# Layer-1 spectral path unified across both pairs (mode pairing, inverse transform along H, weight and DRAM staging), with query projection at half width

A Trainium2 kernel in Tile, reviewed for correctness before it was run.

## The reference

~~~python
import numpy as np
import jax
import jax.numpy as jnp
def _softmax(x, axis=-1):
    return jax.nn.softmax(x, axis=axis)
def _gelu(x):
    return jax.nn.gelu(x, approximate=True)
def _silu(x):
    return jax.nn.silu(x)
def _sigmoid(x):
    return jax.nn.sigmoid(x)
def _layernorm(x, axis=-1, eps=1e-5):
    m = jnp.mean(x, axis=axis, keepdims=True)
    v = jnp.var(x, axis=axis, keepdims=True)
    return (x - m) / jnp.sqrt(v + eps)
def _scatter_add(tgt, idx, src, axis=0):
    return tgt.at[idx].add(src)
def _segment_sum(src, seg, n):
    return jax.ops.segment_sum(src, seg, n)
kernel_name = 'mk_conv_preact_d2_conv_nchw64_e1c7c7'
def setup_inputs(seed: int = 0):
    np.random.seed(seed)
    _w = jnp.asarray
    def _rec_inputs():
        import jax
        import jax.numpy as jnp
        _gk = jax.random.key(seed)
        x = -0.0006537 + 1.001 * jax.random.normal(jax.random.fold_in(_gk, 1), (4, 64, 96, 96), jnp.float32)
        return x
    x = _rec_inputs()
    def _L0_conv_setup():
        import jax, jax.numpy as jnp
        import numpy as np
        key = jax.random.key(seed)
        ks = jax.random.split(key, 10)
        B, C, H, W = (4, 64, 96, 96)
        C8 = C // 8
        R = C // 16
        s = 0.05
        return {'x': jax.random.normal(ks[0], (B, C, H, W), dtype=jnp.float32), 'wq': jax.random.normal(ks[1], (C8, C), dtype=jnp.float32) * s, 'bq': jnp.zeros((C8,), dtype=jnp.float32), 'wk': jax.random.normal(ks[2], (C8, C), dtype=jnp.float32) * s, 'bk': jnp.zeros((C8,), dtype=jnp.float32), 'wv': jax.random.normal(ks[3], (C, C), dtype=jnp.float32) * s, 'bv': jnp.zeros((C,), dtype=jnp.float32), 'ca_w1': jax.random.normal(ks[4], (R, C), dtype=jnp.float32) * s, 'ca_w2': jax.random.normal(ks[5], (C, R), dtype=jnp.float32) * s}
    _L0_conv_all = _L0_conv_setup()
    _L0_conv_in = {k: v for k, v in _L0_conv_all.items() if k in ('wq', 'bq', 'wk', 'bk', 'wv', 'bv', 'ca_w1', 'ca_w2', )}
    del _L0_conv_all
    def _L1_conv_setup():
        import jax, jax.numpy as jnp
        import numpy as np
        key = jax.random.key(seed)
        ks = jax.random.split(key, 5)
        B, C_in, C_out, H, W, k = (16, 64, 64, 256, 256, 16)
        scale = 1.0 / (C_in * C_out)
        return {'u': jax.random.normal(ks[0], (B, C_in, H, W), dtype=jnp.float32), 'W_pos_re': scale * jax.random.normal(ks[1], (C_in, C_out, k, k), dtype=jnp.float32), 'W_pos_im': scale * jax.random.normal(ks[2], (C_in, C_out, k, k), dtype=jnp.float32), 'W_neg_re': scale * jax.random.normal(ks[3], (C_in, C_out, k, k), dtype=jnp.float32), 'W_neg_im': scale * jax.random.normal(ks[4], (C_in, C_out, k, k), dtype=jnp.float32)}
    _L1_conv_all = _L1_conv_setup()
    _L1_conv_in = {k: v for k, v in _L1_conv_all.items() if k in ('W_pos_re', 'W_pos_im', 'W_neg_re', 'W_neg_im', )}
    del _L1_conv_all
    return {
        "x": x,
        "L0_conv_wq": _L0_conv_in["wq"],
        "L0_conv_bq": _L0_conv_in["bq"],
        "L0_conv_wk": _L0_conv_in["wk"],
        "L0_conv_bk": _L0_conv_in["bk"],
        "L0_conv_wv": _L0_conv_in["wv"],
        "L0_conv_bv": _L0_conv_in["bv"],
        "L0_conv_ca_w1": _L0_conv_in["ca_w1"],
        "L0_conv_ca_w2": _L0_conv_in["ca_w2"],
        "L1_conv_W_pos_re": _L1_conv_in["W_pos_re"],
        "L1_conv_W_pos_im": _L1_conv_in["W_pos_im"],
        "L1_conv_W_neg_re": _L1_conv_in["W_neg_re"],
        "L1_conv_W_neg_im": _L1_conv_in["W_neg_im"],
    }
def reference(x, L0_conv_wq, L0_conv_bq, L0_conv_wk, L0_conv_bk, L0_conv_wv, L0_conv_bv, L0_conv_ca_w1, L0_conv_ca_w2, L1_conv_W_pos_re, L1_conv_W_pos_im, L1_conv_W_neg_re, L1_conv_W_neg_im):
    import jax
    import jax.numpy as jnp
    def _L0_conv_ref(x, wq, bq, wk, bk, wv, bv, ca_w1, ca_w2):
        import jax, jax.numpy as jnp
        import numpy as np
        B, C, H, W = x.shape
        N = H * W
        q = jnp.einsum('bchw,oc->bohw', x, wq) + bq[None, :, None, None]
        k = jnp.einsum('bchw,oc->bohw', x, wk) + bk[None, :, None, None]
        v = jnp.einsum('bchw,oc->bohw', x, wv) + bv[None, :, None, None]
        Q = q.reshape(B, -1, N)
        K = k.reshape(B, -1, N)
        V = v.reshape(B, C, N)
        energy = jnp.einsum('bcn,bcm->bnm', Q, K)
        att = jax.nn.sigmoid(energy)
        out = jnp.einsum('bcm,bnm->bcn', V, att).reshape(B, C, H, W)
        out = out + x
        avg = out.mean(axis=(2, 3))
        mx = out.max(axis=(2, 3))
        def mlp(f):
            h = jax.nn.relu(jnp.einsum('bc,rc->br', f, ca_w1))
            return jnp.einsum('br,cr->bc', h, ca_w2)
        scale = jax.nn.sigmoid(mlp(avg) + mlp(mx))
        return out * scale[:, :, None, None]
    def _L1_conv_ref(u, W_pos_re, W_pos_im, W_neg_re, W_neg_im):
        import jax, jax.numpy as jnp
        import numpy as np
        B, C_in, H, W = u.shape
        C_out = W_pos_re.shape[1]
        k = W_pos_re.shape[2]
        W_half = W // 2 + 1
        k_h = min(k, H // 2)
        k_w = min(k, W_half)
        R_pos = (W_pos_re + 1j * W_pos_im)[:, :, :k_h, :k_w]
        R_neg = (W_neg_re + 1j * W_neg_im)[:, :, :k_h, :k_w]
        u_hat = jnp.fft.rfft2(u, norm='ortho')
        top = jnp.einsum('bchw,cohw->bohw', u_hat[:, :, :k_h, :k_w], R_pos)
        bot = jnp.einsum('bchw,cohw->bohw', u_hat[:, :, H - k_h:, :k_w], R_neg)
        v_hat = jnp.zeros((B, C_out, H, W_half), dtype=u_hat.dtype)
        v_hat = v_hat.at[:, :, :k_h, :k_w].set(top)
        v_hat = v_hat.at[:, :, H - k_h:, :k_w].set(bot)
        return jnp.fft.irfft2(v_hat, s=(H, W), norm='ortho')
    def _gn(v, G=32, eps=1e-5):
        B_, C_, H_, W_ = v.shape
        g = v.reshape(B_, G, C_ // G, H_, W_)
        m = jnp.mean(g, axis=(2, 3, 4), keepdims=True)
        s = jnp.var(g, axis=(2, 3, 4), keepdims=True)
        return ((g - m) / jnp.sqrt(s + eps)).reshape(v.shape)
    def _ln_c(v, eps=1e-6):
        m = jnp.mean(v, axis=1, keepdims=True)
        s = jnp.var(v, axis=1, keepdims=True)
        return (v - m) / jnp.sqrt(s + eps)
    def _ln_t(v, eps=1e-5):
        m = jnp.mean(v, axis=-1, keepdims=True)
        s = jnp.var(v, axis=-1, keepdims=True)
        return (v - m) / jnp.sqrt(s + eps)
    def _to_tokens(v):
        B_, C_, H_, W_ = v.shape
        return v.reshape(B_, C_, H_ * W_).transpose(0, 2, 1)
    def _from_tokens(t, like):
        B_, C_, H_, W_ = like.shape
        return t.transpose(0, 2, 1).reshape(B_, C_, H_, W_)
    x = x + _L0_conv_ref(_gn(x), L0_conv_wq, L0_conv_bq, L0_conv_wk, L0_conv_bk, L0_conv_wv, L0_conv_bv, L0_conv_ca_w1, L0_conv_ca_w2)
    x = x + _L1_conv_ref(_gn(x), L1_conv_W_pos_re, L1_conv_W_pos_im, L1_conv_W_neg_re, L1_conv_W_neg_im)
    return x
~~~

## The kernel before

This version passed the check below.

~~~python
from contextlib import ExitStack
import concourse.bass as bass
import concourse.tile as tile
from concourse import mybir
from concourse._compat import with_exitstack
F32 = mybir.dt.float32
F32R = mybir.dt.float32r
AF = mybir.ActivationFunctionType
ALU = mybir.AluOpType
AX = mybir.AxisListType
PSUM = bass.MemoryType.PSUM
P = 128
B, C, H, W = 4, 64, 96, 96
N = H * W
NPAIR = B // 2
C8 = C // 8
R = C // 16
KW = 16
KH = 32
NB = 512
NBLK = N // NB
NCH = N // P
BURST = 6
PART = 3
BURSTS = 2 * NCH // BURST
U = KH * KW * 6
UPAD = 26
STRIP = 8 * W
NSTRIP = N // STRIP
GN_EPS = 1e-5
FIRST = {"wq": P, "wk": P, "wv": P, "pav": P, "bq": 1, "bk": 1, "low": 2, "nhalf": 1, "bv": P}
SECOND = {"w1": 2 * R, "w2": P, "ident": P, "fw": 2 * KW, "fh": 4 * KH, "gh": H, "gw": 4 * W}
PLACE, _at = {}, 0
for _name, _n in {**FIRST, **SECOND}.items():
    PLACE[_name] = slice(_at, _at + _n)
    _at += _n
NCONST = _at
NFIRST = sum(FIRST.values())
@with_exitstack
def tile_kernel(ctx: ExitStack, tc: tile.TileContext, x, cst, spec, out):
    nc = tc.nc
    xf = x.rearrange("b c h w -> (b c) (h w)")
    outf = out.rearrange("b c h w -> (b c) (h w)")
    const = ctx.enter_context(tc.tile_pool(name="const", bufs=1))
    xpool = ctx.enter_context(tc.tile_pool(name="xpool", bufs=1))
    small = ctx.enter_context(tc.tile_pool(name="small", bufs=2))
    work = ctx.enter_context(tc.tile_pool(name="work", bufs=1))
    dram = ctx.enter_context(tc.tile_pool(name="dram", bufs=1, space=bass.MemoryType.DRAM))
    cs = const.tile([P, NCONST], F32, tag="cs", name="cs")
    nc.scalar.dma_start(cs[:, :NFIRST], cst[:, :NFIRST])
    xs = []
    for p in range(NPAIR):
        xt = xpool.tile([P, N], F32, tag=f"x{p}", name=f"x{p}")
        for s in range(9):
            cols = bass.ts(s, N // 9)
            queue = nc.scalar if p == 0 and s % 3 == 1 else nc.sync
            queue.dma_start(xt[:, cols], xf[bass.ts(p, P), cols])
        xs.append(xt)
    nc.scalar.dma_start(cs[:, NFIRST:], cst[:, NFIRST:])
    def named(name, rows=P):
        return cs[:rows, PLACE[name]]
    pav, nhalf, low_sb, ident = named("pav"), named("nhalf"), named("low"), named("ident")
    turn = [0]
    def evacuate(dst, src):
        turn[0] ^= 1
        if turn[0]:
            nc.vector.tensor_copy(dst, src)
        else:
            nc.scalar.copy(dst, src)
    def group_stats(stats, bank, name):
        mv = small.tile([P, 2], F32, tag="mv", name=f"mv_{name}")
        mr = small.tile([P, 2], F32, tag=f"mr_{name}", name=f"mr_{name}")
        t = small.tile([P, 1], F32, tag="t", name=f"t_{name}")
        def first():
            nc.vector.bn_aggr(mv, stats.rearrange("p s k -> p (s k)"))
        def second():
            pm = bank(f"pm_{name}")
            nc.tensor.matmul(pm[:, 0:1], pav, mv[:, 0:1], start=True, stop=True)
            nc.vector.tensor_copy(mr[:, 0:1], pm[:, 0:1])
            d = small.tile([P, 1], F32, tag="d", name=f"d_{name}")
            nc.vector.tensor_tensor(d, mv[:, 0:1], mr[:, 0:1], ALU.subtract)
            nc.vector.scalar_tensor_tensor(t, d, d, mv[:, 1:2], ALU.mult, ALU.add)
        def third():
            pv = bank(f"pv_{name}")
            nc.tensor.matmul(pv[:, 0:1], pav, t, start=True, stop=True)
            ve = small.tile([P, 1], F32, tag="ve", name=f"ve_{name}")
            nc.vector.tensor_scalar(ve, pv[:, 0:1], GN_EPS, None, ALU.add)
            nc.gpsimd.tensor_tensor(mr[:, 1:2], ve, nhalf, ALU.pow)
        return mr, [first, second, third]
    def normalize(dst, src, mr):
        nc.vector.tensor_scalar(dst, src, mr[:, 0:1], mr[:, 1:2], ALU.subtract, ALU.mult)
    class Layer1:
        def __init__(self, p, gate, bank, move, queues, weight_queue):
            self.p, self.gate, self.bank, self.move = p, gate, bank, move
            self.queues, self.weight_queue = queues, weight_queue
            self.stats = small.tile([P, 2 * NSTRIP, 6], F32, tag="stats1", name=f"stats1_{p}")
            self.xts, self.moved, self.move_rows = {}, [], None
            self.ad = dram.tile([H, 2 * KW, P], F32, tag=f"ad{p}", name=f"ad_{p}")
            self.ah = None
            self.vt = None
            self.vd = dram.tile([6, KH, KW * C], F32, tag=f"vd{p}", name=f"vd_{p}")
            self.outs = {}
        def result(self, s, old, load=True):
            p, cols = self.p, bass.ts(s, STRIP)
            if load:
                nc.sync.dma_start(old, xf[bass.ts(p, P), cols])
            nc.vector.scalar_tensor_tensor(xs[p][:, cols], xs[p][:, cols], self.gate, old,
                                           ALU.mult, ALU.add)
            if load:
                self.measure(s)
        def measure(self, s):
            for i in (2 * s, 2 * s + 1):
                nc.vector.bn_stats(self.stats[:, i, :], xs[self.p][:, bass.ts(i, STRIP // 2)])
        def stats_steps(self):
            p = self.p
            mr, steps = group_stats(self.stats, self.bank, f"l1_{p}")
            self.rs = small.tile([P, 3, 2], F32, tag="rs", name=f"rs_{p}")
            def spread():
                pr = self.bank(f"pr_{p}")
                for b in range(2):
                    for part in range(2):
                        nc.tensor.matmul(pr[bass.ts(part, C), bass.ts(b, 2)],
                                         ident[:, bass.ts(b, C)], mr, start=True, stop=True)
                v = pr[:, :4].rearrange("q (b t) -> q t b", t=2)
                m = small.tile([P, 2], F32, tag="m", name=f"m_{p}")
                nc.vector.tensor_scalar(m, v[:, 0, :], float(-H), None, ALU.mult)
                nc.vector.tensor_copy(self.rs[:, 0, :], v[:, 1, :])
                nc.vector.tensor_scalar(self.rs[:, 1, :], v[:, 1, :], -1.0, None, ALU.mult)
                nc.vector.tensor_tensor(self.rs[:, 2, :], m, self.rs[:, 0, :], ALU.mult)
            return steps + [spread]
        def transposes(self, r):
            pt = self.bank(f"pt_{self.p}_{r}")
            for i in range(4):
                nc.tensor.transpose(pt[:W, bass.ts(i, P)], xs[self.p][:, bass.ts(4 * r + i, W)],
                                    ident)
            self.xts[r] = work.tile([W, NB], F32, tag="xT", bufs=5, name=f"xT_{self.p}_{r}")
            if self.move_rows is None:
                self.move(self.xts[r], pt[:W, :])
            elif r < 8:
                self.move_rows(self.xts[r], pt[:W, :])
            else:
                with tc.issue_after(self.moved[r // 4 - 2].ins):
                    self.move_rows(self.xts[r], pt[:W, :])
        def along_w(self, m):
            pa = self.bank(f"pa_{self.p}_{m}")
            for g in range(4):
                nc.tensor.matmul(pa[bass.ts(g, 2 * KW), :], named("fw", W), self.xts[4 * m + g],
                                 start=True, stop=True)
            ae = work.tile([P, NB], F32, tag="ae", bufs=2, name=f"ae_{self.p}_{m}")
            self.moved.append((self.move_rows or self.move)(ae, pa))
            if self.ah is None:
                self.ah = work.tile([P, 2 * KW * P], F32, tag="ah", name=f"ah_{self.p}")
            for g in range(4):
                self.queues[0].dma_start(
                    self.ad[16 * m + 4 * g:16 * m + 4 * g + 4].rearrange("i k c -> k i c"),
                    ae[bass.ts(g, 2 * KW), :].rearrange("k (i c) -> k i c", c=P))
            rows = bass.ts(m, 16)
            self.queues[0].dma_start(self.ah[rows, :], self.ad[rows].rearrange("h k c -> h (k c)"))
        def along_h(self, i):
            b, half = i // 2, i % 2
            ah = self.ah.rearrange("h (s k b c) -> h s k b c", k=KW, b=2, c=C)
            u = self.ut[:, :U].rearrange("q (h k s b) -> q h k s b", k=KW, s=3, b=2)
            if i == 0:
                nc.vector.memset(self.ut[:, U:], 0.0)
            pu = self.bank(f"pu_{self.p}_{i}")
            fh = named("fh", H)
            for k in range(KW // 2):
                for s in range(2):
                    for part in range(2):
                        first = KH * (2 - s - part)
                        nc.tensor.matmul(pu[bass.ts(part, C), bass.ts(k, 2 * KH)],
                                         ah[:H, s, half * (KW // 2) + k, b, :],
                                         fh[:, first:first + 2 * KH],
                                         start=(s == 0), stop=(s == 1))
            v = pu.rearrange("q (k s h) -> q k s h", s=2, h=KH)
            ks = bass.ts(half, KW // 2)
            nc.vector.tensor_scalar(u[:, :, ks, 1:3, b].rearrange("q h k s -> q k s h"), v,
                                    self.rs[:, 0, b:b + 1], None, ALU.mult)
            nc.vector.tensor_scalar(u[:, :, ks, 0, b].rearrange("q h k -> q k h"),
                                    v[:, :, 1, :], self.rs[:, 1, b:b + 1], None, ALU.mult)
        def constant_mode(self):
            for rows, slot, op in ((slice(0, C), 1, ALU.add), (slice(C, P), 2, ALU.add),
                                   (slice(C, P), 0, ALU.subtract)):
                at = self.ut[rows, 2 * slot:2 * slot + 2]
                nc.vector.tensor_tensor(at, at, self.rs[rows, 2, :], op)
        def weights(self, q):
            for g in range(4):
                self.weight_queue.dma_start(self.wts[4 * q + g], spec[4 * q + g])
        def mix(self, q, half):
            if self.vt is None:
                self.vt = work.tile([P, 2, KW, C], F32, tag="ah", name=f"vt_{self.p}")
            pv = self.bank(f"pv_{self.p}_{q}_{half}")
            for k in range(KW // 4):
                kw = half * (KW // 2) + 2 * k
                for g in range(4):
                    at = ((4 * q + g) * KW + kw) * 6
                    nc.tensor.matmul(pv[bass.ts(g, 32), bass.ts(k, 2 * C)],
                                     self.ut[:, at:at + 32],
                                     self.wts[4 * q + g][:, kw * C:(kw + 2) * C],
                                     start=True, stop=True)
            vm = self.vms[q]
            self.move(vm[:, bass.ts(half, NB)], pv)
            if half == 0:
                return
            blocks = vm.rearrange("q (t k o) -> q t k o", k=2, o=C)
            for g in range(4):
                for k in range(2):
                    first = 32 * g + 6 * k
                    self.queues[k].dma_start(
                        self.vd[:, 4 * q + g, :].rearrange(
                            "r (t k o) -> r t k o", k=2, o=C)[:, :, k, :],
                        blocks[first:first + 6, :, k, :])
            if q % 4 == 3:
                rows = slice(4 * q - 12, 4 * q + 4)
                vd = self.vd.rearrange("(s b) h m -> b h s m", b=2)
                for b in range(2):
                    for part in range(2):
                        to = 64 * b + 32 * part
                        self.queues[0].dma_start(
                            self.vt[to + rows.start:to + rows.stop, :, :, :].rearrange(
                                "h e k o -> h e (k o)"),
                            vd[b, rows, 1 - part:3 - part, :])
        def back_h(self, which):
            HQ = H // 4
            pz = [self.bank(f"pz_{self.p}_{b}_{m}") for b, m in which]
            for i in range(16):
                for j in range(4):
                    for n, (b, m) in enumerate(which):
                        rows = bass.ts(b, 2 * KH)
                        nc.tensor.matmul(
                            pz[n][bass.ts(j, 2 * KW), bass.ts(i, HQ)],
                            self.vt[rows, :, :, 16 * m + i].rearrange("q e k -> q (e k)"),
                            cs[rows, PLACE["gh"]][:, bass.ts(j, HQ)], start=True, stop=True)
            for n, (b, m) in enumerate(which):
                at = C * b + 16 * m
                self.move(self.z[:, :, at:at + 16].rearrange("q h m -> q m h"),
                          pz[n][:, :16 * HQ].rearrange("q (m h) -> q m h", h=HQ))
        def back_h_wide(self, i):
            b, e, half = i // 4, i // 2 % 2, i % 2
            rows, ks = bass.ts(b, 2 * KH), bass.ts(half, KW // 2)
            pz = self.bank(f"pz_{self.p}_{i}")
            nc.tensor.matmul(pz[:H, :], cs[rows, PLACE["gh"]],
                             self.vt[rows, e, ks, :].rearrange("q k o -> q (k o)"),
                             start=True, stop=True)
            zt = work.tile([P, NB], F32, tag="ae", bufs=2, name=f"zt_{self.p}_{i}")
            self.move(zt[:H, :], pz[:H, :])
            if i == 0:
                self.zd = dram.tile([H, 2, 2 * KW, C], F32, tag="zd", name=f"zd_{self.p}")
            first = e * KW + half * (KW // 2)
            nc.sync.dma_start(self.zd[:, b, first:first + KW // 2, :],
                              zt[:H, :].rearrange("h (k o) -> h k o", o=C))
            if i % 4 == 3:
                for j in range(4):
                    nc.sync.dma_start(
                        self.z[bass.ts(j, 2 * KW), :, bass.ts(b, C)],
                        self.zd[bass.ts(j, H // 4), b, :, :].rearrange("h k o -> k h o"))
        def back_w(self, i, x1d):
            s = i // 2
            cols = bass.ts(s, STRIP)
            if i % 2 == 0:
                self.old = work.tile([P, STRIP], F32, tag="old", bufs=2, name=f"x1_{self.p}_{s}")
                nc.sync.dma_start(self.old, x1d[:, cols])
            py = self.bank(f"py_{self.p}_{i}")
            nc.tensor.matmul(py[:, :4 * W], self.z[:, i, :], named("gw"), start=True, stop=True)
            o = self.old[:, bass.ts(i % 2, 4 * W)]
            nc.vector.tensor_tensor(o, py[:, :4 * W], o, ALU.add)
            if i % 2:
                nc.sync.dma_start(outf[bass.ts(self.p, P), cols], self.old)
    with tc.tile_pool(name="kv", bufs=1) as kvp, \
            tc.tile_pool(name="q", bufs=2) as qp, \
            tc.tile_pool(name="att", bufs=2) as attp, \
            tc.tile_pool(name="ps_s", bufs=1, space=PSUM) as ps_s, \
            tc.tile_pool(name="ps_a", bufs=2, space=PSUM) as ps_a:
        eb = [ps_s.tile([P, PART, NB], F32, tag=f"e{i}", name=f"e{i}") for i in range(2)]
        kT = kvp.tile([P, NCH // 2, P], F32R, tag="kT", name="kT")
        vT = kvp.tile([P, NCH, P], F32, tag="vT", name="vT")
        def bank_a(name):
            return ps_a.tile([P, NB], F32, tag="a", name=name)
        def halves(src, bias, name):
            shape = [P, src.shape[-1]]
            u = qp.tile(shape, F32, tag="full", name=f"full_{name}", bufs=1)
            h = qp.tile(shape, F32R, tag="high", name=f"high_{name}")
            nc.vector.tensor_scalar(u, src, bias, None, ALU.add)
            nc.vector.tensor_copy(h, u)
            return u, h
        mark = [None]
        def low_or_high(dst, u, h, is_low):
            mark[0] = nc.vector.scalar_tensor_tensor(dst, h.bitcast(F32), is_low, u,
                                                     ALU.mult, ALU.add)
        def later(step):
            with tc.issue_after(mark[0].ins):
                step()
        def keys(p, s):
            pp = bank_a(f"pk_{p}_{s}")
            src = xs[p][:, bass.ts(s, NB)].rearrange("p (a e m) -> p e a m", e=2, m=P)
            for e in range(2):
                cols = bass.ts(e, P // 2)
                nc.tensor.matmul(pp[cols, :NB // 2], named("wk")[:, cols], src[:, e, :, :],
                                 start=True, stop=True)
            ku, kh = halves(pp[:, :NB // 2], named("bk"), f"k_{p}_{s}")
            low_or_high(kT[:, 2 * s:2 * s + 2, :].rearrange("p a m -> p (a m)"), ku, kh,
                        low_sb[:, 1:2])
        def values_of(p, s):
            pp = bank_a(f"pv_{p}_{s}")
            for i in range(4):
                nc.tensor.matmul(pp[:, bass.ts(i, P)], xs[p][:, bass.ts(4 * s + i, P)],
                                 named("wv"), start=True, stop=True)
            nc.vector.tensor_tensor(
                vT[:, 4 * s:4 * s + 4, :], pp.rearrange("p (i m) -> p i m", m=P),
                named("bv").unsqueeze(1).to_broadcast([P, 4, P]), ALU.add)
        def queries(p, n):
            pq = bank_a(f"pq_{p}_{n}")
            nc.tensor.matmul(pq, named("wq"), xs[p][:, bass.ts(n, NB)], start=True, stop=True)
            qu, qh = halves(pq, named("bq"), f"q_{p}_{n}")
            q = qp.tile([P, NB], F32R, tag="q", name=f"q_{p}_{n}")
            low_or_high(q, qu, qh, low_sb[:, 0:1])
            return q
        def energies(p, n, g, q):
            for i in range(BURST):
                t = BURST * g + i
                r = 32 * (t % 4)
                nc.tensor.matmul(eb[i // PART][:, i % PART, :], kT[r:r + 32, t // 4, :],
                                 q[r:r + 32, :], start=True, stop=True)
            at = attp.tile([P, BURST, NB], F32, tag="att", name=f"at_{p}_{n}_{g}")
            for h in range(BURST // PART):
                nc.scalar.activation(at[:, bass.ts(h, PART), :], eb[h], AF.Sigmoid)
            return at
        def attend(acc, g, at):
            for i in range(BURST):
                j, b = (BURST * g + i) // 2, i % 2
                half = slice(b * C, (b + 1) * C)
                nc.tensor.matmul(acc[half, :], vT[:, j, half], at[:, i, :],
                                 start=(j == 0), stop=(j == NCH - 1))
        def stats_of(p):
            stats = small.tile([P, NBLK, 6], F32, tag="stats", name=f"stats0_{p}")
            mr, steps = group_stats(stats, bank_a, f"l0_{p}")
            each = [lambda s=s: nc.vector.bn_stats(stats[:, s, :], xs[p][:, bass.ts(s, NB)])
                    for s in range(NBLK)]
            norm = [lambda s=s: normalize(xs[p][:, bass.ts(s, NB)], xs[p][:, bass.ts(s, NB)], mr)
                    for s in range(NBLK)]
            return each + steps, norm
        sums = [small.tile([P, NBLK], F32, tag=f"sums{p}", name=f"sums_{p}") for p in range(2)]
        maxs = [small.tile([P, NBLK], F32, tag=f"maxs{p}", name=f"maxs_{p}") for p in range(2)]
        def after(p):
            f = small.tile([P, 2], F32, tag="f", name=f"f_{p}")
            hid = small.tile([2 * R, 2], F32, tag="hid", name=f"hid_{p}")
            gate = small.tile([P, 1], F32, tag="gate", name=f"gate_{p}")
            def means():
                tot = small.tile([P, 1], F32, tag="tot", name=f"tot_{p}")
                nc.vector.tensor_reduce(tot, sums[p], AX.X, ALU.add)
                nc.vector.tensor_scalar(f[:, 0:1], tot, 1.0 / N, None, ALU.mult)
                nc.vector.tensor_reduce(f[:, 1:2], maxs[p], AX.X, ALU.max)
            def hidden():
                ph = bank_a(f"ph_{p}")
                nc.tensor.matmul(ph[:2 * R, 0:2], named("w1"), f, start=True, stop=True)
                nc.vector.tensor_scalar(hid, ph[:2 * R, 0:2], 0.0, None, ALU.max)
            def gates():
                pg = bank_a(f"pg_{p}")
                nc.tensor.matmul(pg[:, 0:2], named("w2", 2 * R), hid, start=True, stop=True)
                gsum = small.tile([P, 1], F32, tag="gsum", name=f"gsum_{p}")
                nc.vector.tensor_reduce(gsum, pg[:, 0:2], AX.X, ALU.add)
                nc.scalar.activation(gate, gsum, AF.Sigmoid)
            return gate, [means, hidden, gates]
        each, norm0 = stats_of(0)
        for step in each:
            step()
        norm0[0]()
        norm0[1]()
        keys(0, 0)
        q = queries(0, 0)
        values_of(0, 0)
        later(norm0[2])
        keys(0, 1)
        values_of(0, 1)
        T = NPAIR * NBLK * BURSTS
        mid = [[] for _ in range(T)]
        end = [[] for _ in range(T)]
        for s in range(2, NBLK):
            end[s - 2] += [lambda s=s: keys(0, s)]
            mid[s - 1] += [lambda s=s: values_of(0, s)]
            if s + 1 < NBLK:
                end[s - 2] += [lambda s=s: later(norm0[s + 1])]
        each, norm1 = stats_of(1)
        for i, step in enumerate(each + norm1):
            end[(2 + i // 3) * BURSTS + 2] += [lambda step=step: later(step)]
        last = (NBLK - 1) * BURSTS
        for s in range(NBLK):
            t = last + -(-(4 * s + 1) // 3)
            end[t] += [lambda s=s: keys(1, s)]
            mid[t + 1] += [lambda s=s: values_of(1, s)]
        first = NBLK * BURSTS
        def place(offset, every, steps):
            for i, step in enumerate(steps):
                end[first + offset + every * i] += [lambda step=step: later(step)]
        gate, steps = after(0)
        place(2, 2, steps)
        old_of = lambda s: work.tile([P, STRIP], F32, tag="old", bufs=2, name=f"old_0_{s}")
        l1 = Layer1(0, gate, bank_a, lambda dst, src: nc.vector.tensor_copy(dst, src),
                    (nc.sync, nc.sync), nc.sync)
        x1d = dram.tile([P, N], F32, tag="x1", name="x1d")
        place(9, 3, [lambda s=s: (l1.result(s, old_of(s)), nc.sync.dma_start(
            x1d[:, bass.ts(s, STRIP)], xs[0][:, bass.ts(s, STRIP)])) for s in range(NSTRIP)])
        place(13, 2, [lambda r=r: l1.transposes(r) for r in range(H // 4)])
        place(22, 8, [lambda m=m: l1.along_w(m) for m in range(H // 16)])
        place(64, 2, l1.stats_steps())
        def workspace():
            ws = xpool.tile([P, N], F32, tag="x0", name="ws")
            l1.ut = ws[:, :U + UPAD]
            at = 3104
            l1.wts = [ws[:, at + 1024 * i:at + 1024 * (i + 1)] for i in range(4)] * (KH // 4)
            l1.vms = [ws[:, at + 4096:at + 5120]] * (KH // 4)
            l1.z = ws[:, at:at + 3072].rearrange("q (h m) -> q h m", m=P)
        place(76, 1, [workspace])
        place(80, 4, [lambda i=i: l1.along_h(i) for i in range(4)])
        place(98, 1, [l1.constant_mode])
        place(100, 10, [lambda q=q: l1.weights(q) for q in range(KH // 4)])
        for half in range(2):
            place(106 + 3 * half, 10, [lambda q=q, half=half: l1.mix(q, half)
                                       for q in range(KH // 4)])
        place(200, 3, [lambda i=i: l1.back_h_wide(i) for i in range(8)])
        place(244, 3, [lambda i=i: l1.back_w(i, x1d) for i in range(H // 4)])
        at = energies(0, 0, 0, q)
        qn = None
        for t in range(T):
            p, n, g = t // (NBLK * BURSTS), t // BURSTS % NBLK, t % BURSTS
            nxt = None
            if t + 1 < T:
                p1, n1, g1 = (t + 1) // (NBLK * BURSTS), (t + 1) // BURSTS % NBLK, (t + 1) % BURSTS
                if g1 == 0:
                    q = qn
                nxt = energies(p1, n1, g1, q)
            for step in mid[t]:
                step()
            if g == 0:
                acc = bank_a(f"acc_{p}_{n}")
            attend(acc, g, at)
            at = nxt
            if g == BURSTS - 4 and t + 4 < T:
                m = t // BURSTS + 1
                qn = queries(m // NBLK, m % NBLK)
            for step in end[t]:
                step()
            if g == BURSTS - 1:
                blk = xs[p][:, bass.ts(n, NB)]
                nc.vector.scalar_tensor_tensor(blk, acc, 1.0, blk, ALU.mult, ALU.add,
                                               accum_out=sums[p][:, n:n + 1])
                mark[0] = nc.vector.tensor_reduce(maxs[p][:, n:n + 1], blk, AX.X, ALU.max)
        gate, steps = after(1)
        for step in steps:
            step()
    with tc.tile_pool(name="tail", bufs=1) as tail, \
            tc.tile_pool(name="ps1", bufs=8, space=PSUM) as ps:
        def bank(name):
            return ps.tile([P, NB], F32, tag="b", name=name)
        l1 = Layer1(1, gate, bank, evacuate, (nc.sync, nc.scalar), nc.gpsimd)
        l1.move_rows = lambda dst, src: nc.scalar.copy(dst, src)
        x_again = xpool.tile([P, N], F32, tag="x0", name="x_again")
        for s in range(9):
            cols = bass.ts(s, N // 9)
            nc.sync.dma_start(x_again[:, cols], xf[bass.ts(1, P), cols])
        l1.ut = tail.tile([P, U + UPAD], F32, tag="u", name="u_1")
        l1.wts = [tail.tile([P, KW * C], F32, tag="wt", bufs=12, name=f"wt_{i}")
                  for i in range(12)]
        l1.vms = [tail.tile([P, KW * C], F32, tag="vm", bufs=3, name=f"vm_{q}")
                  for q in range(KH // 4)]
        l1.z = tail.tile([P, H // 4, P], F32, tag="z", name="z_1")
        for s in range(NSTRIP):
            l1.result(s, x_again[:, bass.ts(s, STRIP)], load=False)
            l1.transposes(2 * s)
            l1.transposes(2 * s + 1)
            if s % 2:
                l1.along_w(s // 2)
        for s in range(NSTRIP):
            l1.measure(s)
        for step in l1.stats_steps():
            step()
        for q in range(3):
            l1.weights(q)
        w_late = xpool.tile([P, N], F32, tag="x0", name="w_late")
        l1.wts += [w_late[:, bass.ts(i, KW * C)] for i in range(8)]
        l1.weights(3)
        l1.weights(4)
        for i in range(4):
            l1.along_h(i)
        l1.constant_mode()
        for q in range(KH // 4):
            if q < 3:
                l1.wts += [tail.tile([P, KW * C], F32, tag="wt", bufs=12, name=f"wt_{q}_{g}")
                           for g in range(4)]
                l1.weights(q + 5)
            l1.mix(q, 0)
            l1.mix(q, 1)
        for i in range(4):
            l1.back_h([(0, i), (1, i)])
        HG = 4
        for g in range(H // 4 // HG):
            py = [bank(f"py_{g}_{j}") for j in range(4)]
            for i in range(HG):
                for j in range(4):
                    rows = bass.ts(j, 2 * KW)
                    nc.tensor.matmul(py[j][:, bass.ts(i, W)], l1.z[rows, HG * g + i, :],
                                     named("gw")[rows, bass.ts(j, W)], start=True, stop=True)
            cols = bass.ts(g, 4 * HG * W)
            part = xs[1][:, cols].rearrange("q (i j w) -> q j i w", j=4, w=W)
            for j in range(4):
                nc.vector.tensor_tensor(
                    part[:, j, :, :], py[j][:, :HG * W].rearrange("q (i w) -> q i w", w=W),
                    part[:, j, :, :], ALU.add)
            (nc.sync, nc.scalar)[g % 2].dma_start(outf[bass.ts(1, P), cols], xs[1][:, cols])
def _constants(l0):
    import numpy as np
    kh = np.r_[0:KH // 2, H - KH // 2:H]
    kw = np.arange(KW)
    tw = 2 * np.pi * ((np.arange(W)[:, None] * kw) % W) / W
    th = 2 * np.pi * ((np.arange(H)[:, None] * kh) % H) / H
    cw, sw, ch, sh = np.cos(tw), np.sin(tw), np.cos(th), np.sin(th)
    ortho = 1.0 / np.sqrt(H * W)
    twice = np.where(kw == 0, 1.0, 2.0)[:, None] * ortho
    row = np.arange(P)
    a = np.zeros((P, NCONST), np.float32)
    def put(name, what, rows=slice(0, P)):
        a[rows, PLACE[name]] = what
    for name, w, bias in (("wq", "wq", "bq"), ("wk", "wk", "bk")):
        for col in range(P):
            b, o = col // 32 % 2, col % C8
            a[b * C:(b + 1) * C, PLACE[name].start + col] = l0[w][o]
            a[col, PLACE[bias].start] = l0[bias][o]
    for b in range(2):
        rows = slice(b * C, (b + 1) * C)
        a[rows, PLACE["wv"].start + b * C:PLACE["wv"].start + (b + 1) * C] = l0["wv"].T
        a[rows, PLACE["w1"].start + b * R:PLACE["w1"].start + (b + 1) * R] = l0["ca_w1"].T
        a[b * R:(b + 1) * R, PLACE["w2"].start + b * C:PLACE["w2"].start + (b + 1) * C] = \
            l0["ca_w2"].T
    put("bv", np.tile(l0["bv"], 2)[None, :])
    put("pav", np.kron(np.eye(P // 2), np.full((2, 2), 0.5)))
    put("low", -np.stack([row // 8 % 2, row // 16 % 2], 1))
    put("nhalf", -0.5)
    put("ident", np.eye(P))
    put("fw", np.concatenate([cw, -sw], 1) * ortho, slice(0, W))
    put("fh", np.concatenate([-ch, sh, ch, -sh], 1), slice(0, H))
    gh = np.concatenate([ch.T, sh.T], 0).reshape(2 * KH, H // 4, 4).transpose(0, 2, 1)
    put("gh", np.tile(gh.reshape(2 * KH, H), (2, 1)))
    put("gw", np.kron(np.eye(4), np.concatenate([twice * cw.T, -twice * sw.T], 0)))
    return a
def kernel(**inputs):
    import numpy as np
    import concourse.bacc as bacc
    from concourse.bass_utils import run_bass_kernel_spmd
    given = {k: np.asarray(a) for k, a in inputs.items()}
    l0 = {k[len("L0_conv_"):]: a for k, a in given.items() if k.startswith("L0_conv_")}
    rows = [np.stack([given[f"L1_conv_W_{s}_re"], given[f"L1_conv_W_{s}_im"]])
            .transpose(3, 0, 1, 4, 2) for s in ("pos", "neg")]
    sent = {
        "x": given["x"],
        "cst": _constants(l0),
        "spec": np.concatenate(rows).reshape(KH, P, KW * C),
    }
    nc = bacc.Bacc("TRN2", target_bir_lowering=False, num_devices=1)
    arrays, args = {}, []
    for name, a in sent.items():
        arrays[f"in_{name}_dram"] = np.ascontiguousarray(a)
        args.append(nc.dram_tensor(f"in_{name}_dram", a.shape, mybir.dt.from_np(a.dtype),
                                   kind="ExternalInput").ap())
    args.append(nc.dram_tensor("out_0_dram", (B, C, H, W), F32, kind="ExternalOutput").ap())
    with tile.TileContext(nc) as tc:
        tile_kernel(tc, *args)
    r = run_bass_kernel_spmd(nc, [arrays], core_ids=[0])
    return r.results[0]["out_0_dram"]
~~~

## The change

The change makes DMA runs longer and spreads transfers over more queues. Fourier modes k and k+8 now share one mixing matmul, so each half of the modes leaves as one contiguous run. Both pairs use one `back_h`, which transforms along H with 512-wide matmuls and rearranges through a DRAM scratch `zd`. Pair 1 defers its `ah` loads to the scalar queue and borrows the `z` slot for three weight tiles. Queries are projected for 256 columns per partition half, then copied to the other half.

~~~diff
--- before.py
+++ after.py
@@ -93,12 +93,14 @@
         def __init__(self, p, gate, bank, move, queues, weight_queue):
             self.p, self.gate, self.bank, self.move = p, gate, bank, move
             self.queues, self.weight_queue = queues, weight_queue
             self.stats = small.tile([P, 2 * NSTRIP, 6], F32, tag="stats1", name=f"stats1_{p}")
-            self.xts, self.moved, self.move_rows = {}, [], None
+            self.zt_of = lambda name: work.tile([P, NB], F32, tag="ae", bufs=2, name=name)
+            self.xts, self.moved, self.loads, self.move_rows = {}, [], [], None
             self.ad = dram.tile([H, 2 * KW, P], F32, tag=f"ad{p}", name=f"ad_{p}")
             self.ah = None
             self.vt = None
+            self.zd = dram.tile([H, 2 * KW, 2, C], F32, tag=f"zd{p}", name=f"zd_{p}")
             self.vd = dram.tile([6, KH, KW * C], F32, tag=f"vd{p}", name=f"vd_{p}")
             self.outs = {}
         def result(self, s, old, load=True):
             p, cols = self.p, bass.ts(s, STRIP)
@@ -154,9 +156,14 @@
                 self.queues[0].dma_start(
                     self.ad[16 * m + 4 * g:16 * m + 4 * g + 4].rearrange("i k c -> k i c"),
                     ae[bass.ts(g, 2 * KW), :].rearrange("k (i c) -> k i c", c=P))
             rows = bass.ts(m, 16)
-            self.queues[0].dma_start(self.ah[rows, :], self.ad[rows].rearrange("h k c -> h (k c)"))
+            load = lambda: self.queues[1].dma_start(
+                self.ah[rows, :], self.ad[rows].rearrange("h k c -> h (k c)"))
+            if self.move_rows is None:
+                load()
+            else:
+                self.loads.append(load)
         def along_h(self, i):
             b, half = i // 2, i % 2
             ah = self.ah.rearrange("h (s k b c) -> h s k b c", k=KW, b=2, c=C)
             u = self.ut[:, :U].rearrange("q (h k s b) -> q h k s b", k=KW, s=3, b=2)
@@ -172,89 +179,73 @@
                                          ah[:H, s, half * (KW // 2) + k, b, :],
                                          fh[:, first:first + 2 * KH],
                                          start=(s == 0), stop=(s == 1))
             v = pu.rearrange("q (k s h) -> q k s h", s=2, h=KH)
-            ks = bass.ts(half, KW // 2)
-            nc.vector.tensor_scalar(u[:, :, ks, 1:3, b].rearrange("q h k s -> q k s h"), v,
+            nc.vector.tensor_scalar(u[:, :, half::2, 1:3, b].rearrange("q h k s -> q k s h"), v,
                                     self.rs[:, 0, b:b + 1], None, ALU.mult)
-            nc.vector.tensor_scalar(u[:, :, ks, 0, b].rearrange("q h k -> q k h"),
+            nc.vector.tensor_scalar(u[:, :, half::2, 0, b].rearrange("q h k -> q k h"),
                                     v[:, :, 1, :], self.rs[:, 1, b:b + 1], None, ALU.mult)
         def constant_mode(self):
             for rows, slot, op in ((slice(0, C), 1, ALU.add), (slice(C, P), 2, ALU.add),
                                    (slice(C, P), 0, ALU.subtract)):
                 at = self.ut[rows, 2 * slot:2 * slot + 2]
                 nc.vector.tensor_tensor(at, at, self.rs[rows, 2, :], op)
-        def weights(self, q):
-            for g in range(4):
-                self.weight_queue.dma_start(self.wts[4 * q + g], spec[4 * q + g])
+        def weights(self, rows):
+            for h in rows:
+                self.weight_queue.dma_start(self.wts[h], spec[h])
         def mix(self, q, half):
             if self.vt is None:
                 self.vt = work.tile([P, 2, KW, C], F32, tag="ah", name=f"vt_{self.p}")
             pv = self.bank(f"pv_{self.p}_{q}_{half}")
-            for k in range(KW // 4):
-                kw = half * (KW // 2) + 2 * k
+            K4 = KW // 4
+            for k in range(K4):
+                kw = half * K4 + k
                 for g in range(4):
-                    at = ((4 * q + g) * KW + kw) * 6
-                    nc.tensor.matmul(pv[bass.ts(g, 32), bass.ts(k, 2 * C)],
-                                     self.ut[:, at:at + 32],
-                                     self.wts[4 * q + g][:, kw * C:(kw + 2) * C],
-                                     start=True, stop=True)
-            vm = self.vms[q]
-            self.move(vm[:, bass.ts(half, NB)], pv)
+                    at = ((4 * q + g) * KW + 2 * kw) * 6
+                    nc.tensor.matmul(
+                        pv[bass.ts(g, 32), :].rearrange("q (n k o) -> q n k o", n=2, o=C)[
+                            :, :, k, :],
+                        self.ut[:, at:at + 32],
+                        self.wts[4 * q + g].rearrange("q (n k o) -> q n k o", n=2, o=C)[
+                            :, :, kw, :], start=True, stop=True)
+            vm = self.vms[q].rearrange("q (n m) -> q n m", n=2)
+            self.move(vm[:, :, bass.ts(half, K4 * C)], pv.rearrange("q (n m) -> q n m", n=2))
             if half == 0:
                 return
-            blocks = vm.rearrange("q (t k o) -> q t k o", k=2, o=C)
             for g in range(4):
-                for k in range(2):
-                    first = 32 * g + 6 * k
-                    self.queues[k].dma_start(
-                        self.vd[:, 4 * q + g, :].rearrange(
-                            "r (t k o) -> r t k o", k=2, o=C)[:, :, k, :],
-                        blocks[first:first + 6, :, k, :])
+                for n in range(2):
+                    first = 32 * g + 6 * n
+                    self.queues[n].dma_start(self.vd[:, 4 * q + g, bass.ts(n, KW // 2 * C)],
+                                             vm[first:first + 6, n, :])
             if q % 4 == 3:
                 rows = slice(4 * q - 12, 4 * q + 4)
                 vd = self.vd.rearrange("(s b) h m -> b h s m", b=2)
                 for b in range(2):
                     for part in range(2):
                         to = 64 * b + 32 * part
-                        self.queues[0].dma_start(
+                        (self.queues[0] if part and q > 4 else self.weight_queue).dma_start(
                             self.vt[to + rows.start:to + rows.stop, :, :, :].rearrange(
                                 "h e k o -> h e (k o)"),
                             vd[b, rows, 1 - part:3 - part, :])
-        def back_h(self, which):
-            HQ = H // 4
-            pz = [self.bank(f"pz_{self.p}_{b}_{m}") for b, m in which]
-            for i in range(16):
+        def back_h(self, e, half, batches):
+            first = e * KW + half * (KW // 2)
+            ks = slice(first, first + KW // 2)
+            pz = [self.bank(f"pz_{self.p}_{b}_{e}_{half}") for b in batches]
+            for b, pb in zip(batches, pz):
+                rows = bass.ts(b, 2 * KH)
+                nc.tensor.matmul(pb[:H, :], cs[rows, PLACE["gh"]],
+                                 self.vt[rows, e, bass.ts(half, KW // 2), :].rearrange(
+                                     "q k o -> q (k o)"), start=True, stop=True)
+            for b, pb in zip(batches, pz):
+                zt = self.zt_of(f"zt_{self.p}_{b}_{first}")
+                self.move(zt[:H, :], pb[:H, :])
+                self.queues[1].dma_start(self.zd[:, ks, b, :],
+                                         zt[:H, :].rearrange("h (k o) -> h k o", o=C))
+            if batches[-1] == 1:
                 for j in range(4):
-                    for n, (b, m) in enumerate(which):
-                        rows = bass.ts(b, 2 * KH)
-                        nc.tensor.matmul(
-                            pz[n][bass.ts(j, 2 * KW), bass.ts(i, HQ)],
-                            self.vt[rows, :, :, 16 * m + i].rearrange("q e k -> q (e k)"),
-                            cs[rows, PLACE["gh"]][:, bass.ts(j, HQ)], start=True, stop=True)
-            for n, (b, m) in enumerate(which):
-                at = C * b + 16 * m
-                self.move(self.z[:, :, at:at + 16].rearrange("q h m -> q m h"),
-                          pz[n][:, :16 * HQ].rearrange("q (m h) -> q m h", h=HQ))
-        def back_h_wide(self, i):
-            b, e, half = i // 4, i // 2 % 2, i % 2
-            rows, ks = bass.ts(b, 2 * KH), bass.ts(half, KW // 2)
-            pz = self.bank(f"pz_{self.p}_{i}")
-            nc.tensor.matmul(pz[:H, :], cs[rows, PLACE["gh"]],
-                             self.vt[rows, e, ks, :].rearrange("q k o -> q (k o)"),
-                             start=True, stop=True)
-            zt = work.tile([P, NB], F32, tag="ae", bufs=2, name=f"zt_{self.p}_{i}")
-            self.move(zt[:H, :], pz[:H, :])
-            if i == 0:
-                self.zd = dram.tile([H, 2, 2 * KW, C], F32, tag="zd", name=f"zd_{self.p}")
-            first = e * KW + half * (KW // 2)
-            nc.sync.dma_start(self.zd[:, b, first:first + KW // 2, :],
-                              zt[:H, :].rearrange("h (k o) -> h k o", o=C))
-            if i % 4 == 3:
-                for j in range(4):
-                    nc.sync.dma_start(
-                        self.z[bass.ts(j, 2 * KW), :, bass.ts(b, C)],
-                        self.zd[bass.ts(j, H // 4), b, :, :].rearrange("h k o -> k h o"))
+                    (self.queues[0], self.weight_queue)[j % 2].dma_start(
+                        self.z[32 * j + first:32 * j + first + KW // 2, :, :],
+                        self.zd[bass.ts(j, H // 4), ks, :, :].rearrange("h k b o -> k h (b o)"))
         def back_w(self, i, x1d):
             s = i // 2
             cols = bass.ts(s, STRIP)
             if i % 2 == 0:
@@ -309,12 +300,22 @@
                 vT[:, 4 * s:4 * s + 4, :], pp.rearrange("p (i m) -> p i m", m=P),
                 named("bv").unsqueeze(1).to_broadcast([P, 4, P]), ALU.add)
         def queries(p, n):
             pq = bank_a(f"pq_{p}_{n}")
-            nc.tensor.matmul(pq, named("wq"), xs[p][:, bass.ts(n, NB)], start=True, stop=True)
-            qu, qh = halves(pq, named("bq"), f"q_{p}_{n}")
+            half = NB // 2
+            for e in range(2):
+                rows = bass.ts(e, P // 2)
+                nc.tensor.matmul(pq[rows, :half], named("wq")[:, rows],
+                                 xs[p][:, n * NB + e * half:n * NB + (e + 1) * half],
+                                 start=True, stop=True)
+            qu, qh = halves(pq[:, :half], named("bq"), f"q_{p}_{n}")
             q = qp.tile([P, NB], F32R, tag="q", name=f"q_{p}_{n}")
-            low_or_high(q, qu, qh, low_sb[:, 0:1])
+            for e in range(2):
+                rows, cols = bass.ts(e, P // 2), bass.ts(e, half)
+                low_or_high(q[rows, cols], qu[rows, :], qh[rows, :], low_sb[rows, 0:1])
+                for b in range(2):
+                    to, of = 64 * (1 - e) + 32 * b, 64 * e + 32 * b
+                    nc.vector.tensor_copy(q[to:to + 32, cols], q[of:of + 32, cols])
             return q
         def energies(p, n, g, q):
             for i in range(BURST):
                 t = BURST * g + i
@@ -412,13 +413,13 @@
             l1.z = ws[:, at:at + 3072].rearrange("q (h m) -> q h m", m=P)
         place(76, 1, [workspace])
         place(80, 4, [lambda i=i: l1.along_h(i) for i in range(4)])
         place(98, 1, [l1.constant_mode])
-        place(100, 10, [lambda q=q: l1.weights(q) for q in range(KH // 4)])
+        place(100, 10, [lambda q=q: l1.weights(range(4 * q, 4 * q + 4)) for q in range(KH // 4)])
         for half in range(2):
             place(106 + 3 * half, 10, [lambda q=q, half=half: l1.mix(q, half)
                                        for q in range(KH // 4)])
-        place(200, 3, [lambda i=i: l1.back_h_wide(i) for i in range(8)])
+        place(200, 3, [lambda i=i: l1.back_h(i // 4, i // 2 % 2, [i % 2]) for i in range(8)])
         place(244, 3, [lambda i=i: l1.back_w(i, x1d) for i in range(H // 4)])
         at = energies(0, 0, 0, q)
         qn = None
         for t in range(T):
@@ -462,37 +463,42 @@
         l1.wts = [tail.tile([P, KW * C], F32, tag="wt", bufs=12, name=f"wt_{i}")
                   for i in range(12)]
         l1.vms = [tail.tile([P, KW * C], F32, tag="vm", bufs=3, name=f"vm_{q}")
                   for q in range(KH // 4)]
-        l1.z = tail.tile([P, H // 4, P], F32, tag="z", name="z_1")
+        l1.zt_of = lambda name: tail.tile([P, NB], F32, tag="wt", bufs=12, name=name)
+        w_mid = tail.tile([P, 3 * KW * C], F32, tag="z", name="w_mid")
         for s in range(NSTRIP):
             l1.result(s, x_again[:, bass.ts(s, STRIP)], load=False)
             l1.transposes(2 * s)
             l1.transposes(2 * s + 1)
             if s % 2:
                 l1.along_w(s // 2)
+            if s in (7, 9, 11):
+                for load in (l1.loads[s // 2 - 3:s // 2 - 2] if s < 11 else l1.loads[2:]):
+                    with tc.issue_after(l1.moved[s // 2].ins):
+                        load()
         for s in range(NSTRIP):
             l1.measure(s)
         for step in l1.stats_steps():
             step()
-        for q in range(3):
-            l1.weights(q)
+        l1.weights(range(12))
         w_late = xpool.tile([P, N], F32, tag="x0", name="w_late")
-        l1.wts += [w_late[:, bass.ts(i, KW * C)] for i in range(8)]
-        l1.weights(3)
-        l1.weights(4)
+        l1.wts += [w_mid[:, bass.ts(i, KW * C)] for i in range(3)]
+        l1.wts += [w_late[:, bass.ts(i, KW * C)] for i in range(9)]
+        l1.weights(range(12, 24))
         for i in range(4):
             l1.along_h(i)
         l1.constant_mode()
         for q in range(KH // 4):
-            if q < 3:
+            if q < 2:
                 l1.wts += [tail.tile([P, KW * C], F32, tag="wt", bufs=12, name=f"wt_{q}_{g}")
                            for g in range(4)]
-                l1.weights(q + 5)
+                l1.weights(range(24 + 4 * q, 28 + 4 * q))
             l1.mix(q, 0)
             l1.mix(q, 1)
+        l1.z = tail.tile([P, H // 4, P], F32, tag="z", name="z_1")
         for i in range(4):
-            l1.back_h([(0, i), (1, i)])
+            l1.back_h(i // 2, i % 2, [0, 1])
         HG = 4
         for g in range(H // 4 // HG):
             py = [bank(f"py_{g}_{j}") for j in range(4)]
             for i in range(HG):
~~~

## The check

The check is the build for the chip, then a run in the instruction-level simulator with its race detector on. The run must end, and the outputs must be finite and agree with the reference within bounds. The ways it can end:

A. it passes
B. a data race: two accesses to the same memory (SBUF, PSUM or DRAM) that nothing orders, a PSUM bank conflict among them
C. a semaphore race: a wait that different increments can meet, or an increment or clear that is not ordered with a wait and can change what the wait sees
D. deadlock or hang: instructions wait on each other for ever, whether the build finds the cycle, the simulator stops, or the run times out
E. NaN or inf turns up in an output or on the way
F. wrong values: finite, but they differ from the reference by more than the check allows
G. a read of memory that was never written or still holds another tile's data, or an access out of bounds
H. the build refuses the kernel: no space, an operand or instruction that the hardware rules do not allow, or a check of the builder such as low-precision accumulation
I. the chip stops the program with an error

## The review, before the run

**Query layout (riskiest).**
- The columns of `wq`, and the `bq` and `low` rows, repeat every 64 rows. `pq[rows, :half]` therefore holds columns 0..255 in rows 0–63 and columns 256..511 in rows 64–127.
- The two `start=True` matmuls write different quadrants, so neither disturbs the other.
- `low_or_high` writes `q[0:64, 0:256]` and `q[64:128, 256:512]`.
- The copies use `to = 64 * (1 - e) + 32 * b` and `of = 64 * e + 32 * b`. They map 0→64 and 32→96 for e=0, and 64→0 and 96→32 for e=1. Every cell of `q` is written once, and the batch order 0,1,0,1 is kept.
- Each copy covers 32 partitions from a quadrant start and has one tensor input. A copy therefore cannot be the first instruction of the two-input quadrant hang in the Trainium skill's "VectorE: DVE Perf Modes" page.
- Two features are new here: a Vector copy that shifts partitions, and a Vector read of `F32R` without the `.bitcast(F32)` used on `h`. If the build objects, it will be here. Values already rounded to F32R survive a second rounding.

**Mode order.**
- `along_h` puts mode `half*8+k` at slot `2k+half` through `half::2`, which gives 8 slots for either half. Mode 0 stays at slot 0, so `constant_mode` is still right.
- `mix` reads slots `2kw` and `2kw+1`, which are modes kw and kw+8. Its weights `[:, :, kw, :]` with n=2 are the same two modes. Rows 0–5 with n=0 and rows 6–11 with n=1 are the wanted blocks.
- The `vm` column is `n*512 + kw*64 + o`, so `vd` gets natural mode order.
- The highest `at` is (31·16+14)·6 = 3060, and 3060+32 = 3092 ≤ 3098. The pad is set by `memset`.
- Each `pv` quadrant receives four disjoint single-shot matmuls, so the cleared written-bits lose no sums. All 512 columns are filled.

**back_h.**
- `first` takes 0, 8, 16 and 24. Rows `32*j + first` for j in 0..3 cover all 128 partitions of `z`.
- `zd` row j·24+i is image row 4i+j, by the `gh` permutation. That matches `gw` in both readers.
- Both batches are in `zd` before the load: `batches[-1] == 1` holds on the second call for pair 0 and on every call for pair 1.
- Pair 0's `z` overlays `wts` within one tile `ws`, so overlap tracking orders it after the last `mix`.

**Deferred loads.**
- s=7 gives `loads[0:1]`, s=9 gives `loads[1:2]`, and s=11 gives `loads[2:]`. All six run.
- `rows` is local to each call, so no closure is stale.
- Each load waits for `ad` writes fed by ACT copies that precede it, so that wait closes no cycle on the scalar queue.
- `ah_1` waits for `vt_0`, which pair 0's `back_h` releases earlier.

**Weights and slots for pair 1.**
- The count is 12 + 3 + 9 + 4 + 4 = 32. Nine slices of 1024 fill `w_late` exactly, since 9216 = N. Three fill `w_mid`, at the same 12,288 bytes per partition as `z`.
- `wt` is written in the order 12 tiles, 8 reloads, then 8 `zt`. The reloads wait for mixes 0 and 1, which need only earlier loads. The `zt` tiles come after all mixing, because `vt` rows 16–31 need q=7.
- `z` waits for `w_mid`, last read in mix q=3.
- gpsimd carries weights, then `vt` and `z` loads. None of these feeds an earlier entry of that queue.

**Other.**
- `vt` rows 0–15 and 16–31 are loaded at q=3 and q=7 for every b and part.
- Cross-queue DRAM traffic goes through pool tiles, so Tile orders write and read.
- `back_h` uses one bank at a time in the two-slot pool, and two of eight in the tail.
- SBUF use does not grow, and the `full` and `high` query tiles shrink.

Least trust: `nc.vector.tensor_copy(q[to:to + 32, cols], q[of:of + 32, cols])`, for legality rather than values.

A 78%, B 3%, C 1%, D 4%, E 1%, F 3%, G 2%, H 7%, I 1%

Forecast: A

## The result

The version passed the check. It also gave the right result on a Trainium2 chip.

## Which parts matter

Each of these was run through the same check:

- the change without its part at lines 193 to 219 (from `for k in range(KW // 4):`) of the kernel before: passed the check

## Why

The version passed and gave the right result on a chip. What keeps each risky place sound comes from the code. The one run with a part left out limits what the pass proves.

**Queries.** `q` is now filled in four quadrants from two sources. `low_or_high(q[rows, cols], ...)` writes the two diagonal blocks. `nc.vector.tensor_copy(q[to:to + 32, cols], q[of:of + 32, cols])` fills the other two, with 0→64, 32→96, 64→0 and 96→32. The duplicate is legitimate because the columns of `wq` and the rows of `bq` and `low` repeat every 64. Both tensor inputs of `low_or_high` start on the same partitions. The pass shows that the build and simulator accept an `F32R` copy across quadrants. Leaving out one copy would have left part of `q` unwritten for the energy matmuls (not run).

**Projection banks.** `pq[rows, :half]` is written by two `start=True` matmuls on partitions 0–63 and 64–127. In `mix`, the matmuls of one quadrant write disjoint columns once each. No open sum can lose its written-bits.

**Coverage of `z`.** The destination `self.z[32 * j + first:32 * j + first + KW // 2, :, :]`, with `first` in 0, 8, 16, 24 and j in 0..3, names all 128 partitions. The guard `if batches[-1] == 1` holds the load until both batches are in `zd`. That works for pair 0, called with `[i % 2]`, and for pair 1, called with `[0, 1]`. With pair 0 called batch 1 first, the load would read a `zd` half not yet written (not run).

**Slots in the tail.** `w_mid` and `z` share a slot of 12,288 bytes per partition. `z` is first written after mix q=3 has read `w_mid`. The weight count is 12 + 3 + 9 + 8 = 32. For their slots the `wt` reloads wait for mixes 0 and 1, which need none of the reloaded tiles. A reload queued ahead of weights needed by those mixes could have closed a cycle (not run).

**Deferred `ah` loads.** The slices `[0:1]`, `[1:2]` and `[2:]` issue all six. Each is traced after the `along_w` that writes its rows of `ad`, and Tile orders the DRAM read behind that write.

**Mode order.** `along_h` puts mode m at slot 2·(m mod 8) + m//8, and the new `mix` pairs slots 2kw and 2kw+1 with weights kw and kw+8. By the code this is right.

The run without lines 193 to 219 keeps `half::2` in `along_h`, since those lines stand above the part, but restores the old `mix`. The old `mix` takes slot s as mode s, so only slots 0 and 15 meet their own weights and 14 of 16 modes along W are mispaired. That version passed as well.

The check therefore does not see the pairing of modes. A likely reason is size. `scale = 1.0 / (C_in * C_out)` is 1/4096. For group-normalised, noise-like input the layer-1 term comes to about 1e-3, added to values of order one or more (an estimate, not run).

The evidence settles that the build accepts the kernel, it ends, no race is reported and outputs are finite and within the check's bounds. It does not settle the values of the spectral path more finely than those bounds; beyond that they rest on the index trace. No run tests how sharply the check sees the query path.

## On a chip

The chip run adds evidence on what a simulator pass leaves open here, such as the `F32R` partition-shifting copies, but only for that run and within whatever bounds were used. If those bounds resemble the check's, the chip result says as little about the mode pairing as the simulator does; this rests on the left-out-part run and the code. That a PSUM collision lets the run finish but with an error status rests on the Trainium skill's "PSUM — Partial Sum Buffer" page.

## The review in hindsight

The forecast was right. It was decided by closing coverage and order place by place: four quadrants of `q`, 128 partitions of `z`, 32 weight blocks, six loads. The place given least trust, the `q` copy, proved legal.

There is one real gap. The review says of the new slots "which are modes kw and kw+8. Its weights `[:, :, kw, :]` with n=2 are the same two modes", and gives F 3% on such traces. The trace is correct, but the review never compared the size of the layer-1 term with the output. `scale = 1.0 / (C_in * C_out)` in the setup shows the term is tiny, so even a mispairing could pass. The run that restored the old `mix` under the new `along_h` bears this out. For the mode order, low odds on F were justified by the weak sight of the check as much as by the correct indices.

## What to carry to other kernels

When a layout changes in a producer and its consumer, trace the slot-to-meaning map on both sides, because a passing run may not confirm it. Here a version with 14 of 16 modes mispaired still passed. Before reading a pass as proof of values, estimate how large the changed term is beside the output it is added to. Such a pass does test legality, ordering and reads of memory never written, as far as the build and the simulator model them.
